# A change to a kernel

A Trainium2 kernel in Tile. Each change is traced through the code before it is run; then its result is given, and at the end why.

## The kernel

This version passes the check below. Parts that the changes do not touch are left out, as marked.

~~~python
from contextlib import ExitStack
import concourse.bass as bass
import concourse.tile as tile
from concourse import mybir
from concourse.bass import ds
from concourse.masks import make_identity
from concourse._compat import with_exitstack
F32 = mybir.dt.float32
I32 = mybir.dt.int32
BF16 = mybir.dt.bfloat16
AF = mybir.ActivationFunctionType
ALU = mybir.AluOpType
AX = mybir.AxisListType
ENG = mybir.EngineType
P = 128
D = 64
L = 3
T = 4
CH = T * P
BIG = 1.0e30
M_INIT = -1.0e20
NONE = 1.0e6
EPS = 1e-5
W = 32
BITS = 5
FAR = 2.0**100
GS = 4
LB = 4
FB = 3
@with_exitstack
def general_path(
    ctx: ExitStack,
    tc: tile.TileContext,
    x: bass.AP,
    src: bass.AP,
    dst: bass.AP,
    ea: bass.AP,
# ... lines 38 to 49 left out
):
    nc = tc.nc
    N = out.shape[0]
    NB = x.shape[0] // P
    NC = dst.shape[0]
    GS = 4
    groups = [(g, min(GS, NB - g)) for g in range(0, NB, GS)]
    J = -(-NC * NB // P)
    const = ctx.enter_context(tc.tile_pool(name="const", bufs=1))
    dram = ctx.enter_context(tc.tile_pool(name="dram", bufs=1, space=bass.MemoryType.DRAM))
    state = ctx.enter_context(tc.tile_pool(name="state", bufs=1))
    psum = ctx.enter_context(tc.tile_pool(name="psum", bufs=2, space=bass.MemoryType.PSUM))
    def ps(tag):
        return psum.tile([P, 512], F32, tag=tag, name=f"ps_{tag}")
    ident = const.tile([P, P], F32, name="ident")
    make_identity(nc, ident)
    wcat = const.tile([D, L, 3 * D], F32, name="wcat")
    bcat = const.tile([P, L, 3 * D], F32, name="bcat")
    for i, (w, b) in enumerate(((Wv, bv), (Wk, bk), (Ws, bs))):
        cols = slice(i * D, (i + 1) * D)
        nc.sync.dma_start(wcat[:, :, cols], w.rearrange("l i o -> i l o"))
        nc.scalar.dma_start(bcat[:, :, cols], b.partition_broadcast(P))
    wq = const.tile([D, L, D], F32, name="wq")
    nc.sync.dma_start(wq, Wq.rearrange("l i o -> i l o"))
    bqT = const.tile([D, L], F32, name="bqT")
    with nc.allow_non_contiguous_dma(reason="three columns"):
        nc.scalar.dma_start(bqT, bq.rearrange("l o -> o l"))
    we = const.tile([D, L, D], F32, name="we")
    nc.sync.dma_start(we, We.rearrange("l i o -> i l o"))
    ev = const.tile([P, L, D], F32, name="ev")
    nc.sync.dma_start(ev[D:P], We.rearrange("l i o -> i l o"))
    eq = const.tile([D, L, P], F32, name="eq")
# ... lines 82 to 87 left out
    gb = const.tile([P, L - 1, 2, D], F32, name="gb")
    nc.scalar.dma_start(gb[:, :, 0, :], gamma.partition_broadcast(P))
    nc.scalar.dma_start(gb[:, :, 1, :], beta.partition_broadcast(P))
    eps = const.tile([P, 1], F32, name="eps")
    nc.vector.memset(eps, EPS)
    src_sb = const.tile([P, NC * T], I32, name="src_sb")
    nc.scalar.dma_start(src_sb, src)
    y = state.tile([P, NB, D], F32, name="y")
    nc.sync.dma_start(y, x.rearrange("(b p) d -> p b d", p=P))
    sk = state.tile([P, NB, D], F32, name="sk")
    qq = state.tile([P, NB * P], F32, name="qq")
    acc = state.tile([P, NB * P], F32, name="acc")
    meta = state.tile([P, NB, 3], F32, name="meta")
    pairs = dram.tile([P * J, 2], I32, name="pairs")
    n_pairs = const.tile([1, 1], I32, name="n_pairs")
    with tc.tile_pool(name="plan", bufs=1) as plan:
        NK = -(-NC // P)
        rows = plan.tile([P, NK, CH], I32, name="rows")
        first = plan.tile([P, NK], F32, name="first")
        last = plan.tile([P, NK], F32, name="last")
# ... lines 108 to 115 left out
        base = plan.tile([P, NB], F32, name="base")
        nc.gpsimd.iota(base, pattern=[[P, NB]], base=0, channel_multiplier=0, allow_small_or_imprecise_dtypes=True)
        chunk = plan.tile([P, NK], F32, name="chunk")
        nc.gpsimd.iota(chunk, pattern=[[P, NK]], base=0, channel_multiplier=1, allow_small_or_imprecise_dtypes=True)
        c_lo = plan.tile([P, NK], F32, name="c_lo")
        nc.vector.tensor_scalar(c_lo, chunk, -NONE, None, ALU.add)
        c_hi = plan.tile([P, NK], F32, name="c_hi")
        nc.vector.tensor_scalar(c_hi, chunk, 1.0, None, ALU.add)
        p_lo, p_hi = ps("a"), ps("s")
        for k in range(NK):
            has = plan.tile([P, NB], F32, tag="has", bufs=2, name="has")
            nc.vector.tensor_scalar(has, base, first[:, k : k + 1], None, ALU.is_gt)
            nc.vector.scalar_tensor_tensor(has, base, last[:, k : k + 1], has, ALU.is_le, ALU.mult)
            for col, p in ((c_lo, p_lo), (c_hi, p_hi)):
                m = plan.tile([P, NB], F32, tag="m", bufs=4, name="m")
                nc.vector.tensor_scalar(m, has, col[:, k : k + 1], None, ALU.mult)
                nc.tensor.transpose(p[:NB, k * P : (k + 1) * P], m, ident)
        span = plan.tile([NB, 3], F32, name="span")
# ... lines 134 to 138 left out
        ones = plan.tile([NB, P], F32, name="ones")
        nc.vector.memset(ones, 1.0)
        spread = plan.tile([NB, 2, P], F32, name="spread")
        nc.vector.tensor_scalar(spread[:, 0, :], ones, span[:, 0:1], None, ALU.mult)
        nc.vector.tensor_scalar(spread[:, 1, :], ones, span[:, 2:3], None, ALU.mult)
        upto = plan.tile([NB, NB], F32, name="upto")
# ... lines 145 to 151 left out
        end = plan.tile([P, NB], F32, name="end")
        nc.vector.tensor_copy(end, p_end[:, :NB])
        shift = plan.tile([P, NB], F32, name="shift")
        nc.vector.tensor_copy(shift, p_first[:, :NB])
        step = plan.tile([P, NB], F32, name="step")
# ... lines 157 to 159 left out
        pair = plan.tile([P, J], F32, name="pair")
        nc.gpsimd.iota(pair, pattern=[[1, J]], base=0, channel_multiplier=J, allow_small_or_imprecise_dtypes=True)
        of_b = plan.tile([P, J], F32, name="of_b")
        nc.vector.memset(of_b, 0.0)
        of_c = plan.tile([P, J], F32, name="of_c")
        nc.vector.tensor_scalar(of_c, pair, shift[:, 0:1], None, ALU.add)
        for b in range(NB - 1):
            past = plan.tile([P, J], F32, tag="past", bufs=2, name="past")
# ... lines 168 to 170 left out
        both = plan.tile([P, J, 2], I32, name="both")
# ... lines 172 to 184 left out
    def norm(pool, t, i):
        stat = pool.tile([P, NB], F32, tag="stat", name="stat", bufs=2)
        sq = pool.tile([P, NB, D], F32, tag="sq", name="sq", bufs=1)
        nc.vector.tensor_reduce(stat, t, AX.X, ALU.add)
        nc.vector.tensor_scalar(stat, stat, 1.0 / D, None, ALU.mult)
        nc.vector.tensor_tensor(t, t, stat.unsqueeze(2).to_broadcast([P, NB, D]), ALU.subtract)
        nc.scalar.activation(sq, t, AF.Square)
        var = pool.tile([P, NB], F32, tag="stat", name="var", bufs=2)
        nc.vector.tensor_reduce(var, sq, AX.X, ALU.add)
        nc.scalar.activation(var, var, AF.Sqrt, bias=eps, scale=1.0 / D)
        nc.vector.reciprocal(var, var)
        nc.vector.tensor_tensor(t, t, var.unsqueeze(2).to_broadcast([P, NB, D]), ALU.mult)
        if i is not None:
            for k, op in ((0, ALU.mult), (1, ALU.add)):
                nc.vector.tensor_tensor(t, t, gb[:, i, k : k + 1, :].to_broadcast([P, NB, D]), op)
    for layer in range(L):
        table = dram.tile([NB * P, 2 * D], F32, name=f"table{layer}")
        with tc.tile_pool(name=f"node{layer}", bufs=2) as work:
            for g, n in groups:
# ... lines 204 to 206 left out
                xT = work.tile([D, GS * P], F32, name="xT")
# ... lines 208 to 210 left out
                qT = work.tile([D, GS * P], F32, name="qT")
# ... lines 212 to 215 left out
                kv = work.tile([P, GS, 2 * D], F32, name="kv")
# ... lines 217 to 234 left out
        with tc.tile_pool(name=f"ahead{layer}", bufs=1) as ahead, tc.tile_pool(name=f"edge{layer}", bufs=2) as work:
# ... lines 236 to 257 left out
            def attend(pipe, iv, loaded):
# ... lines 259 to 266 left out
                cur = work.tile([P, 3], F32, name="cur", bufs=3)
                nc.vector.tensor_copy(cur, meta[:, ds(b, 1), :])
                q = work.tile([P, P], F32, name="q", bufs=3)
# ... lines 270 to 273 left out
                featT = work.tile([P, CH], F32, name="featT")
# ... lines 275 to 277 left out
                score = work.tile([P, CH], F32, name="score")
                nc.vector.tensor_scalar(score, to, cur[:, 0:1], -BIG, ALU.not_equal, ALU.mult)
                new = work.tile([P, 2], F32, name="new", bufs=3)
# ... lines 281 to 290 left out
                neg = work.tile([P, 1], F32, name="neg", bufs=3)
                nc.vector.tensor_scalar(neg, new[:, 0:1], -1.0, None, ALU.mult)
                keep = work.tile([P, 1], F32, name="keep", bufs=3)
                nc.scalar.activation(keep, cur[:, 1:2], AF.Exp, bias=neg)
                total_p = work.tile([P, 1], F32, name="total_p", bufs=3)
                prob = work.tile([P, CH], F32, name="prob")
# ... lines 297 to 300 left out
                probT = work.tile([P, CH], F32, name="probT")
# ... lines 302 to 314 left out
        with tc.tile_pool(name=f"post{layer}", bufs=2) as work:
            inv = work.tile([P, NB], F32, name="inv", bufs=1)
            nc.vector.tensor_scalar(inv, meta[:, :, 2], 1.0e-30, None, ALU.max)
            nc.vector.reciprocal(inv, inv)
            for g, n in groups:
                w = work.tile([P, GS, P], F32, name="w")
# ... lines 321 to 329 left out
                wT = work.tile([P, GS * P], F32, name="wT")
# ... lines 331 to 345 left out
    with tc.tile_pool(name="end", bufs=1) as work:
        x0 = work.tile([P, NB, D], F32, name="x0")
        nc.sync.dma_start(x0, x.rearrange("(b p) d -> p b d", p=P))
        top = work.tile([P, NB], F32, name="top")
        nc.vector.tensor_reduce(top, y, AX.X, ALU.max)
        nc.vector.tensor_tensor(y, y, top.unsqueeze(2).to_broadcast([P, NB, D]), ALU.subtract)
        ex = work.tile([P, NB, D], F32, name="ex")
        nc.scalar.activation(ex, y, AF.Exp)
        lse = work.tile([P, NB], F32, name="lse")
# ... lines 355 to 384 left out
):
    nc = tc.nc
    N = out.shape[0]
    NB = x.shape[0] // P
    NC = dst.shape[0]
    NK = -(-NC // P)
    R = P + 2
    end = max(0, NB - 2)
    groups = [(g, min(GS, end - g)) for g in range(0, end, GS)] + [(end, NB - end)]
    done = []
    for g, n in groups:
        f = min(1.0, (g + n) * P / N)
        slack = 1.0 + 6.0 * (NC * CH * f * (1.0 - f)) ** 0.5 / CH
        done.append(min(NC, int(-(-f * NC // 1) + slack)))
    done[-1] = NC
    batches = [(c, min(LB, NC - c)) for c in range(0, NC, LB)]
    units = list(batches)
    if units[-1][1] > 1:
        c, m = units.pop()
        units += [(c, m - 1), (c + m - 1, 1)]
    unit_of = [(u, j) for u, (c, m) in enumerate(units) for j in range(m)]
    const = ctx.enter_context(tc.tile_pool(name="const", bufs=1))
    dram = ctx.enter_context(tc.tile_pool(name="dram", bufs=1, space=bass.MemoryType.DRAM))
    state = ctx.enter_context(tc.tile_pool(name="state", bufs=1))
    psum = ctx.enter_context(tc.tile_pool(name="psum", bufs=2, space=bass.MemoryType.PSUM))
    feats = ctx.enter_context(tc.tile_pool(name="feats", bufs=FB))
    tos = ctx.enter_context(tc.tile_pool(name="tos", bufs=3))
    turns = ctx.enter_context(tc.tile_pool(name="turns", bufs=1))
    ahead = ctx.enter_context(tc.tile_pool(name="ahead", bufs=3))
    work = ctx.enter_context(tc.tile_pool(name="work", bufs=2))
    small = ctx.enter_context(tc.tile_pool(name="small", bufs=3))
    nodes = ctx.enter_context(tc.tile_pool(name="nodes", bufs=2))
    def ps(tag):
        return psum.tile([P, 512], F32, tag=tag, name=f"ps_{tag}")
    xts = [x] + [dram.tile([NB * P, D], F32, name=f"x{i}") for i in range(1, L)]
    HEAD = FB * LB * T
    src_a = const.tile([P, HEAD], I32, name="src_a")
    nc.sync.dma_start(src_a, src[:, :HEAD])
    src_b = const.tile([P, NC * T], I32, name="src_b")
    loaded = {}
    def fetch(layer, k):
        c0, m = batches[k]
        feat = feats.tile([P, LB, T, 2 * D], F32, name="feat")
        nc.sync.dma_start(
            feat[:, :m, :, D:].rearrange("p c t d -> p (c t) d"),
            ea[c0 : c0 + m].rearrange("c (t p) d -> p (c t) d", p=P),
        )
        loaded[layer, k] = feat
    def gather(layer, k):
        c0, m = batches[k]
        feat = loaded[layer, k]
        index = src_a if (c0 + m) * T <= HEAD else src_b
        for c in range(m):
            for t in range(T):
                i = (c0 + c) * T + t
                nc.gpsimd.indirect_dma_start(
                    out=feat[:, c, t, :D],
                    out_offset=None,
                    in_=xts[layer][:, :],
                    in_offset=bass.IndirectOffsetOnAxis(ap=index[:, i : i + 1], axis=0),
                )
    ident = const.tile([P, P], F32, name="ident")
    make_identity(nc, ident)
    count = const.tile([P, 1], F32, name="count")
    nc.gpsimd.iota(count, pattern=[[0, 1]], base=0, channel_multiplier=1, allow_small_or_imprecise_dtypes=True)
    rows = [turns.tile([P, CH], I32, name="rows", bufs=NK) for k in range(NK)]
    for k in range(NK):
        n = min(P, NC - k * P)
        nc.sync.dma_start(rows[k][:n, :], dst[k * P : k * P + n, :])
    ke = const.tile([D, 2, L, D], F32, name="ke")
    nc.scalar.dma_start(ke[:, 0], Wk.rearrange("l i o -> i l o"))
    nc.scalar.dma_start(ke[:, 1], We.rearrange("l i o -> i l o"))
    wq = const.tile([D, L, D], F32, name="wq")
    nc.scalar.dma_start(wq, Wq.rearrange("l i o -> i l o"))
    bqT = const.tile([D, L], F32, name="bqT")
    bkT = const.tile([D, L], F32, name="bkT")
# ... lines 461 to 463 left out
    ws = const.tile([D, L, D], F32, name="ws")
    nc.scalar.dma_start(ws, Ws.rearrange("l i o -> i l o"))
    sb = const.tile([P, L, D], F32, name="sb")
    nc.scalar.dma_start(sb, bs.partition_broadcast(P))
    def rows_of(g, n):
        y = nodes.tile([P, GS, D], F32, name="xr")[:, :n]
        nc.sync.dma_start(y, x[g * P : (g + n) * P, :].rearrange("(j p) d -> p j d", p=P))
        return y
    early = [rows_of(g, n) for g, n in groups[:2]]
    for k in range(FB):
        fetch(0, k)
        gather(0, k)
    spans = dram.tile([NK * P, 2], F32, name="spans")
    places = dram.tile([NC, BITS + 1, CH], BF16, name="places")
    base = const.tile([1, NC], I32, name="base")
    ends = turns.tile([1, NC, 2], F32, name="ends")
    span = const.tile([P, NK, 2], F32, name="span")
    tables = [dram.tile([(NB + 1) * P, R], F32, name=f"part{h}") for h in range(2)]
    empty = const.tile([P, R], F32, name="empty")
    qq = state.tile([P, (NB + 1) * P], F32, name="qq")
    sk = state.tile([P, NB, D + 1], F32, name="sk")
    eps = const.tile([P, 1], F32, name="eps")
    def locate(k):
        n = min(P, NC - k * P)
        place = turns.tile([P, CH], F32, name="place")
        nc.vector.tensor_scalar(place[:n], rows[k][:n], float(N), span[:n, k, 0:1], ALU.min, ALU.subtract)
        bits = turns.tile([P, BITS + 1, CH], BF16, name="bits")
        nc.vector.memset(bits[:, BITS, :], 1.0)
        for b in reversed(range(BITS)):
            nc.vector.tensor_scalar(bits[:n, b, :], place[:n], 2.0**b, None, ALU.is_ge)
            if b:
                nc.vector.scalar_tensor_tensor(place[:n], bits[:n, b, :], -(2.0**b), place[:n], ALU.mult, ALU.add)
            yield
        nc.sync.dma_start(places[k * P : k * P + n], bits[:n])
    own = const.tile([P, 1], F32, name="own")
    nc.vector.tensor_copy(own, count)
    bit = const.tile([P, BITS + 1], F32, name="bit")
    for b in (6, 5) + tuple(reversed(range(BITS))):
        h = bit[:, min(b, BITS) : min(b, BITS) + 1]
        nc.vector.tensor_scalar(h, own, 2.0**b, None, ALU.is_ge)
        nc.vector.scalar_tensor_tensor(own, h, -(2.0**b), own, ALU.mult, ALU.add)
    nc.vector.tensor_reduce(bit[:, BITS:], bit[:, :BITS], AX.X, ALU.add)
    nc.vector.tensor_scalar(bit[:, BITS:], bit[:, BITS:], -1.0, None, ALU.mult)
    nc.vector.tensor_scalar(bit[:, :BITS], bit[:, :BITS], 2.0, -1.0, ALU.mult, ALU.add)
    code = const.tile([P, LB * (BITS + 1)], F32, name="code")
    nc.vector.memset(code, 0.0)
    for j in range(LB):
        nc.vector.tensor_copy(
            code[j * W : (j + 1) * W, j * (BITS + 1) : (j + 1) * (BITS + 1)], bit[j * W : (j + 1) * W, :]
        )
    pc = ps("a")
    nc.tensor.transpose(pc[: LB * (BITS + 1), :P], code, ident)
    codeT = const.tile([LB * (BITS + 1), P], BF16, name="codeT")
    nc.vector.tensor_scalar(codeT, pc[: LB * (BITS + 1), :P], FAR, None, ALU.mult)
    nc.vector.memset(eps, EPS)
    nc.vector.memset(empty, 0.0)
    nc.vector.memset(empty[:, P : P + 1], -M_INIT)
    nc.vector.memset(qq[:, NB * P :], 0.0)
    nc.vector.memset(span, 0.0)
    for k in range(NK):
        n = min(P, NC - k * P)
        nc.vector.tensor_reduce(span[:n, k, 0:1], rows[k][:n, :], AX.X, ALU.min)
        nc.vector.tensor_reduce(span[:n, k, 1:2], rows[k][:n, :], AX.X, ALU.max)
    nc.vector.tensor_scalar(span, span, float(N), None, ALU.min)
    nc.sync.dma_start(spans.rearrange("(k p) two -> p k two", p=P), span)
    nc.sync.dma_start(
        ends.rearrange("p c two -> p (c two)"), spans[:NC, :].rearrange("(o c) two -> o (c two)", o=1)
    )
    eq = const.tile([D, L, P], F32, name="eq")
    def widen(i):
        pw = ps("a")
        for h in range(2):
            nc.tensor.transpose(pw[:D, h * D : (h + 1) * D], ke[:, h, i, :], ident[:D, :D])
        nc.vector.tensor_copy(eq[:, i, :], pw[:D, :P])
    def judge():
        first, last = ends[:, :, 0], ends[:, :, 1]
        need = turns.tile([1, NC], F32, name="need")
        nc.vector.memset(need, 0.0)
        for (g, n), c in zip(groups, done):
            if c < NC:
                nc.vector.memset(need[:, c:], float((g + n) * P))
                yield
        have = turns.tile([1, NC], F32, name="have")
        nc.vector.memset(have, float((GS - 1) * P))
        for k in range(2, len(groups) + 1):
            nodes_ready = (groups[k][0] - 1) * P if k < len(groups) else NB * P
            nc.vector.memset(have[:, 6 + k - 2 :], float(nodes_ready))
            yield
        odd = turns.tile([1, 4, NC], F32, name="odd")
        nc.vector.memset(odd, 0.0)
        nc.vector.tensor_tensor(odd[:, 0, :], last, first, ALU.subtract)
        nc.vector.tensor_scalar(odd[:, 0, :], odd[:, 0, :], float(W), None, ALU.is_ge)
        yield
        if NC > 2:
            nc.vector.tensor_tensor(odd[:, 1, : NC - 2], last[:, : NC - 2], first[:, 2:], ALU.is_ge)
        nc.vector.tensor_tensor(odd[:, 2, :], need, first, ALU.is_gt)
        yield
        nc.vector.tensor_tensor(odd[:, 3, :], first, have, ALU.is_gt)
        worst = turns.tile([1, 1], F32, name="worst")
        nc.vector.tensor_reduce(worst, odd.rearrange("o k c -> o (k c)"), AX.X, ALU.max)
        nc.vector.tensor_copy(irregular, worst)
    ve = const.tile([P, L, D], F32, name="ve")
    bvb = const.tile([P, L, D], F32, name="bvb")
    gb = const.tile([P, L - 1, 2, D], F32, name="gb")
    def late():
        for g, n in groups + [(NB, 1)]:
            for h in range(2):
                nc.scalar.dma_start(
                    tables[h][g * P : (g + n) * P, :].rearrange("(b p) c -> p b c", p=P),
                    empty.unsqueeze(1).to_broadcast([P, n, R]),
                )
            if g == 0:
                nc.scalar.dma_start(src_b, src)
                nc.scalar.dma_start(ve[:D], Wv.rearrange("l i o -> i l o"))
                nc.scalar.dma_start(ve[D:P], We.rearrange("l i o -> i l o"))
                nc.scalar.dma_start(bvb, bv.partition_broadcast(P))
                nc.scalar.dma_start(gb[:, :, 0, :], gamma.partition_broadcast(P))
                nc.scalar.dma_start(gb[:, :, 1, :], beta.partition_broadcast(P))
            elif g // GS < L:
                widen(g // GS)
            yield
        for k in range(1, NK):
            yield from locate(k)
        yield from judge()
    def project(layer, g, n, y):
        pt = ps("a")
        for j in range(n):
            nc.tensor.transpose(pt[:D, j * P : (j + 1) * P], y[:, j, :], ident)
        xT = nodes.tile([D, GS * P], F32, name="xT")
        nc.vector.tensor_copy(xT[:, : n * P], pt[:D, : n * P])
        yield
        pq = ps("s")
        nc.tensor.matmul(pq[:D, : n * P], wq[:, layer, :], xT[:, : n * P], start=True, stop=True)
        qT = nodes.tile([D, GS * P], F32, name="qT")
        nc.scalar.activation(qT[:, : n * P], pq[:D, : n * P], AF.Identity, bias=bqT[:, layer : layer + 1])
        yield
        pe = ps("p")
        nc.tensor.matmul(pe[:, : n * P], eq[:, layer, :], qT[:, : n * P], start=True, stop=True)
        nc.scalar.activation(qq[:, g * P : (g + n) * P], pe[:, : n * P], AF.Copy, scale=D**-0.5)
        pk = ps("g")[:, : n * (D + 1)].rearrange("p (j c) -> p j c", j=n)
        for j in range(n):
            nc.tensor.matmul(pk[:, j, :D], xT[:, j * P : (j + 1) * P], ws[:, layer, :], start=True, stop=True)
            nc.tensor.matmul(
                pk[:, j, D:], qT[:, j * P : (j + 1) * P], bkT[:, layer : layer + 1], start=True, stop=True
            )
        nc.vector.tensor_tensor(
            sk[:, g : g + n, :D], pk[:, :, :D], sb[:, layer : layer + 1, :].to_broadcast([P, n, D]), ALU.add
        )
        nc.vector.tensor_scalar(sk[:, g : g + n, D], pk[:, :, D], D**-0.5, None, ALU.mult)
    def begin(g, n, y=None):
        if y is None:
            y = rows_of(g, n)
            yield
        yield from project(0, g, n, y)
    def norm(t, n, i):
        stat = small.tile([P, GS, nc.vector.BN_STATS_DIM], F32, name="stat")
        mv = small.tile([P, GS, nc.vector.BN_AGGR_DIM], F32, name="mv")
        for j in range(n):
            nc.vector.bn_stats(out=stat[:, j, :], in_=t[:, j, :])
        for j in range(n):
            nc.vector.bn_aggr(out=mv[:, j, :], in_=stat[:, j, :])
        dev = small.tile([P, GS], F32, name="dev")[:, :n]
        nc.scalar.activation(dev, mv[:, :n, 1], AF.Sqrt, bias=eps)
        yield
        nc.vector.reciprocal(dev, dev)
        for j in range(n):
            nc.vector.tensor_scalar(
                t[:, j, :], t[:, j, :], mv[:, j, 0:1], dev[:, j : j + 1], ALU.subtract, ALU.mult
            )
        if i is not None:
            for k, op in ((0, ALU.mult), (1, ALU.add)):
                nc.vector.tensor_tensor(t, t, gb[:, i, k : k + 1, :].to_broadcast([P, n, D]), op)
    def finish(layer, g, n):
        at_end = g + n == NB
        both = nodes.tile([P, 2, GS, R], F32, name="both")
        for h in range(2):
            nc.sync.dma_start(
                both[:, h, :n, :], tables[h][g * P : (g + n) * P, :].rearrange("(j p) c -> p j c", p=P)
            )
        xr = rows_of(g, n) if layer == L - 1 else None
        yield
        mm = small.tile([P, 2, GS], F32, name="mm")[:, :, :n]
        qb = sk[:, g : g + n, D].unsqueeze(1).to_broadcast([P, 2, n])
        nc.vector.tensor_tensor(mm, qb, both[:, :, :n, P], ALU.subtract)
        top = small.tile([P, GS], F32, name="top")[:, :n]
        nc.vector.tensor_tensor(top, mm[:, 0], mm[:, 1], ALU.max)
        nc.vector.tensor_tensor(mm, mm, top.unsqueeze(1).to_broadcast([P, 2, n]), ALU.subtract)
        nc.scalar.activation(mm, mm, AF.Exp)
        if at_end and layer < L - 1:
            nc.scalar.preload_act_table(AF.Sqrt)
        yield
        w = nodes.tile([P, 2, GS, P], F32, name="w")
        nc.vector.tensor_tensor(
            w[:, :, :n, :], both[:, :, :n, :P], mm.unsqueeze(3).to_broadcast([P, 2, n, P]), ALU.mult
        )
        nc.vector.tensor_tensor(w[:, 0, :n], w[:, 0, :n], w[:, 1, :n], ALU.add)
        yield
        pt = ps("a")
        for j in range(n):
            nc.tensor.transpose(pt[:, j * P : (j + 1) * P], w[:, 0, j, :], ident)
        wT = nodes.tile([P, GS * P], F32, name="wT")
        nc.scalar.copy(wT[:, : n * P], pt[:, : n * P])
        el = small.tile([P, 2, GS], F32, name="el")[:, :, :n]
        nc.vector.tensor_tensor(el, mm, both[:, :, :n, P + 1], ALU.mult)
        inv = small.tile([P, GS], F32, name="inv")
        has = small.tile([P, GS], F32, name="has")[:, :n]
        nc.vector.tensor_tensor(has, el[:, 0], el[:, 1], ALU.add)
        nc.vector.tensor_scalar(inv[:, :n], has, 1.0e-30, None, ALU.max)
        nc.vector.reciprocal(inv[:, :n], inv[:, :n])
        nc.vector.tensor_tensor(has, has, inv[:, :n], ALU.mult)
        vb = nodes.tile([P, GS, D], F32, name="vb")[:, :n]
        nc.vector.tensor_tensor(
            vb,
            bvb[:, layer : layer + 1, :].to_broadcast([P, n, D]),
            has.unsqueeze(2).to_broadcast([P, n, D]),
            ALU.mult,
        )
        nc.vector.tensor_tensor(vb, vb, sk[:, g : g + n, :D], ALU.add)
        yield
        po = ps("g")[:, : n * D].rearrange("p (j d) -> p j d", d=D)
        for j in range(n):
            nc.tensor.matmul(po[:, j, :], wT[:, j * P : (j + 1) * P], ve[:, layer, :], start=True, stop=True)
        y = nodes.tile([P, GS, D], F32, name="y")[:, :n]
        for j in range(n):
            nc.vector.scalar_tensor_tensor(
                y[:, j, :], po[:, j, :], inv[:, j : j + 1], vb[:, j, :], ALU.mult, ALU.add
            )
        nc.vector.tensor_scalar(y, y, 0.0, None, ALU.max)
        if layer < L - 1:
            yield from norm(y, n, layer)
            nc.sync.dma_start(
                xts[layer + 1][g * P : (g + n) * P, :].rearrange("(j p) d -> p j d", p=P), y
            )
            written.add((layer, g))
            yield
            yield from project(layer + 1, g, n, y)
            return
        top = small.tile([P, GS], F32, name="high")[:, :n]
        nc.vector.tensor_reduce(top, y, AX.X, ALU.max)
        nc.vector.tensor_tensor(y, y, top.unsqueeze(2).to_broadcast([P, n, D]), ALU.subtract)
        ex = nodes.tile([P, GS, D], F32, name="ex")[:, :n]
        nc.scalar.activation(ex, y, AF.Exp)
        if at_end:
            nc.scalar.preload_act_table(AF.Ln)
        nc.vector.tensor_tensor(y, y, xr, ALU.add)
        yield
        lse = small.tile([P, GS], F32, name="lse")
        nc.vector.tensor_reduce(lse[:, :n], ex, AX.X, ALU.add)
        nc.scalar.activation(lse[:, :n], lse[:, :n], AF.Ln)
        if at_end:
            nc.scalar.preload_act_table(AF.Sqrt)
        yield
        for j in range(n):
            nc.vector.tensor_scalar(y[:, j, :], y[:, j, :], lse[:, j : j + 1], None, ALU.subtract)
        yield from norm(y, n, None)
        full = min(n, N // P - g)
        if full:
            nc.sync.dma_start(out[g * P : (g + full) * P, :].rearrange("(j p) d -> p j d", p=P), y[:, :full])
        if full < n:
            nc.sync.dma_start(out[(g + full) * P :, :], y[: N - (g + full) * P, full, :])
    active = []
    written = set()
    def advance():
        for g in list(active):
            if next(g, active) is active:
                active.remove(g)
    class Unit:
        def __init__(self, layer, c, m):
            self.layer, self.c, self.m = layer, c, m
            self.b = []
            self.q = ahead.tile([P, LB, W], F32, name="q")
            self.to = tos.tile([LB * (BITS + 1), CH], BF16, name="to")
            nc.sync.dma_start(
                self.to[: m * (BITS + 1), :], places[c : c + m].rearrange("c b e -> (c b) e")
            )
        def ask(self, j):
            c = self.c + j
            b = nc.values_load(
                base[0:1, c : c + 1],
                engines=(ENG.SP,),
                min_val=0,
                max_val=NB * P,
                skip_runtime_bounds_check_because="the least of a chunk's nodes, NB*128 at most",
            )
            self.b.append(b)
            nc.sync.dma_start(self.q[:, j, :], qq[:, ds(b, W)])
        def feat(self, j):
            c = self.c + j
            return loaded[self.layer, c // LB][:, c % LB]
        def turn(self, j):
            if j == 0:
                self.featT = work.tile([P, LB, CH], F32, name="featT")
            pt = ps("a")
            for t in range(T):
                nc.tensor.transpose(pt[:, t * P : (t + 1) * P], self.feat(j)[:, t, :], ident)
            nc.scalar.copy(self.featT[:, j, :], pt)
        def mask(self):
            self.p_s = ps("s")
            k, n = self.m * (BITS + 1), self.m * W
            nc.tensor.matmul(self.p_s[:n], codeT[:k, :n], self.to[:k, :], start=True, stop=False)
        def scores(self):
            n = self.m * W
            for j in range(self.m):
                nc.tensor.matmul(
                    self.p_s[j * W : (j + 1) * W, :], self.q[:, j, :], self.featT[:, j, :], start=False, stop=True
                )
            self.part = work.tile([P, R], F32, name="part", bufs=4)
            top = small.tile([P, 1], F32, name="most")
            nc.vector.tensor_reduce(top[:n], self.p_s[:n], AX.X, ALU.max)
            neg = self.part[:n, P : P + 1]
            nc.vector.tensor_scalar(neg, top[:n], -1.0, -M_INIT, ALU.mult, ALU.min)
            self.prob = work.tile([P, CH], F32, name="prob")
            nc.scalar.activation(
                self.prob[:n], self.p_s[:n], AF.Exp, bias=neg, accum_out=self.part[:n, P + 1 : P + 2]
            )
        def weights(self):
            n = self.m * W
            p_t = ps("p").rearrange("p (t n) -> p t n", t=T)
            for t in range(T):
                nc.tensor.transpose(p_t[:, t, :n], self.prob[:n, t * P : (t + 1) * P], ident[:n, :n])
            self.probT = work.tile([P, T, P], F32, name="probT")
            nc.vector.tensor_copy(self.probT[:, :, :n], p_t[:, :, :n])
        def sums(self):
            p_g = ps("g")
            for t in range(T):
                for j in range(self.m):
                    nc.tensor.matmul(
                        p_g[j * W : (j + 1) * W, :P],
                        self.probT[:, t, j * W : (j + 1) * W],
                        self.feat(j)[:, t, :],
                        start=(t == 0),
                        stop=(t == T - 1),
                    )
            n = self.m * W
            nc.scalar.copy(self.part[:n, :P], p_g[:n, :P])
        def store(self):
            for j, b in enumerate(self.b):
                nc.sync.dma_start(
                    tables[(self.c + j) % 2][ds(b, W), :], self.part[j * W : (j + 1) * W, :]
                )
    widen(0)
    first = begin(*groups[0], early[0])
    next(first)
    rest = locate(0)
    next(rest), next(rest)
    next(first)
    next(rest), next(rest)
    for _ in first:
        pass
    for _ in rest:
        pass
    nc.vector.tensor_copy(base, ends[:, :, 0])
    active.append(begin(*groups[1], early[1]))
    active.append(late())
    advance()
    waiting = [begin(g, n) for g, n in groups[2:]]
    NQ = 3
    chunks = {}
    def ask(layer, c):
        u, j = unit_of[c]
        if j == 0:
            chunks[layer, u] = Unit(layer, *units[u])
        chunks[layer, u].ask(j)
    def begin_layer(layer):
        for c in range(NQ):
            ask(layer, c)
    begin_layer(0)
    for layer in range(L):
        todo = list(zip(done, groups))
        for i in range(NC):
            u, j = unit_of[i]
            if i % LB == 0 and i // LB >= 2:
                k = i // LB - 2 + FB
                if k < len(batches):
                    fetch(layer, k)
                    gather(layer, k)
                elif layer + 1 < L and k - len(batches) < FB:
                    fetch(layer + 1, k - len(batches))
            if i + NQ < NC:
                ask(layer, i + NQ)
            if i == NC - 1 and layer + 1 < L:
                begin_layer(layer + 1)
            ended = [None] + [
                chunks[layer, unit_of[i - k][0]] if i >= k and unit_of[i - k][0] != unit_of[i - k + 1][0] else None
                for k in (1, 2, 3)
            ]
# ... lines 850 to 854 left out
                ended[1].mask()
                ended[1].scores()
            this = chunks[layer, u]
            if i == NC - 1:
                if ended[2]:
                    ended[2].sums()
                if ended[1]:
                    ended[1].weights()
                this.mask()
            this.turn(j)
            if ended[3]:
                ended[3].store()
            while todo and todo[0][0] < NC and i >= sum(units[unit_of[todo[0][0] - 1][0]]) + 2:
                active.append(finish(layer, *todo.pop(0)[1]))
            if waiting:
                active.append(waiting.pop(0))
            advance()
            if i >= NC - 9:
# ... lines 873 to 881 left out
        this.store()
        while active:
            advance()
        while todo:
            active.append(finish(layer, *todo.pop(0)[1]))
        if layer + 1 < L:
            while not all((layer, g) in written for g, n in groups):
                advance()
            for k in range(FB):
                if (layer + 1, k) not in loaded:
                    fetch(layer + 1, k)
                gather(layer + 1, k)
        else:
            while active:
                advance()
def kernel_body(tc: tile.TileContext, *args):
    nc = tc.nc
    with tc.tile_pool(name="flag", bufs=1) as pool:
        irregular = pool.tile([1, 1], I32, name="irregular")
        with tc.manual_schedule(engines={ENG.PE, ENG.DVE, ENG.Activation, ENG.SP, ENG.Pool}):
            main_path(tc, *args, irregular)
        flag = nc.values_load(irregular[0:1, 0:1], min_val=0, max_val=1, skip_runtime_bounds_check_because="a comparison")
        with tc.If(flag > 0):
            general_path(tc, *args)
_W = ["Wq", "bq", "Wk", "bk", "Wv", "bv", "We", "Ws", "bs", "ln_gamma", "ln_beta"]
def kernel(**inputs):
# ... lines 908 to 910 left out
    x, src, dst, ea = (np.asarray(inputs[n]) for n in ("x", "src", "dst", "edge_attr_64"))
    N, E = x.shape[0], src.shape[0]
    NP, NC = -(-N // P) * P, -(-E // CH)
    EP = NC * CH
# ... lines 915 to 926 left out
    args = [nc.dram_tensor(n, a.shape, mybir.dt.from_np(a.dtype), kind="ExternalInput").ap() for n, a in arrays.items()]
    args.append(nc.dram_tensor("out_0", (N, D), F32, kind="ExternalOutput").ap())
# ... lines 929 to 933 left out
~~~

## The check

Each version is built for the chip and then run in the instruction-level simulator with its race detector on. The run must end, and the outputs must be finite and agree with the reference within bounds. A version can fail by a data race, a semaphore race, a deadlock, NaN or inf, wrong values, a read of memory that it has not written, or a refusal by the build. The simulator fills memory that was never written with NaN and refuses most reads of bytes that still belong to an earlier tile. Tile gives a tile its slot at its first write; tiles of one tag take their slots in the order in which the code first writes them, while other ready work may be reordered; a deadlock over slots is found when the kernel is built.

## Change 1, to the kernel above

~~~diff
--- before.py
+++ after.py
@@ -26,7 +26,10 @@
 FAR = 2.0**100
 GS = 4
 LB = 4
-FB = 3
+FB = 5
+KB = 8
+PAUSES = (0, 3, 4)
+LEAD = 3
 @with_exitstack
 def general_path(
     ctx: ExitStack,
@@ -407,6 +410,8 @@
     dram = ctx.enter_context(tc.tile_pool(name="dram", bufs=1, space=bass.MemoryType.DRAM))
     state = ctx.enter_context(tc.tile_pool(name="state", bufs=1))
     psum = ctx.enter_context(tc.tile_pool(name="psum", bufs=2, space=bass.MemoryType.PSUM))
+    inputs = ctx.enter_context(tc.tile_pool(name="inputs", bufs=2))
+    picks = ctx.enter_context(tc.tile_pool(name="picks", bufs=2))
     feats = ctx.enter_context(tc.tile_pool(name="feats", bufs=FB))
     tos = ctx.enter_context(tc.tile_pool(name="tos", bufs=3))
     turns = ctx.enter_context(tc.tile_pool(name="turns", bufs=1))
@@ -415,7 +420,11 @@
     small = ctx.enter_context(tc.tile_pool(name="small", bufs=3))
     nodes = ctx.enter_context(tc.tile_pool(name="nodes", bufs=2))
     def ps(tag):
-        return psum.tile([P, 512], F32, tag=tag, name=f"ps_{tag}")
+        return psum.tile([P, 512], F32, tag=tag, name=f"ps_{tag}", bufs=1 if tag in "gx" else 2)
+    xins = [inputs.tile([P, NB, D], F32, name="xin")]
+    start = inputs.tile([P, NB, D], F32, name="xin").rearrange("p b d -> p (b d)")
+    def picked(layer, k):
+        return batches[k][1] == LB and (layer or k >= LEAD)
     xts = [x] + [dram.tile([NB * P, D], F32, name=f"x{i}") for i in range(1, L)]
     HEAD = FB * LB * T
     src_a = const.tile([P, HEAD], I32, name="src_a")
@@ -436,6 +445,8 @@
         index = src_a if (c0 + m) * T <= HEAD else src_b
         for c in range(m):
             for t in range(T):
+                if c * T + t == LB * T - 1 and picked(layer, k):
+                    continue
                 i = (c0 + c) * T + t
                 nc.gpsimd.indirect_dma_start(
                     out=feat[:, c, t, :D],
@@ -447,7 +458,8 @@
     make_identity(nc, ident)
     count = const.tile([P, 1], F32, name="count")
     nc.gpsimd.iota(count, pattern=[[0, 1]], base=0, channel_multiplier=1, allow_small_or_imprecise_dtypes=True)
-    rows = [turns.tile([P, CH], I32, name="rows", bufs=NK) for k in range(NK)]
+    assert NK * CH + 2 * NC <= NB * D
+    rows = [start[:, k * CH : (k + 1) * CH].bitcast(I32) for k in range(NK)]
     for k in range(NK):
         n = min(P, NC - k * P)
         nc.sync.dma_start(rows[k][:n, :], dst[k * P : k * P + n, :])
@@ -469,10 +481,15 @@
         y = nodes.tile([P, GS, D], F32, name="xr")[:, :n]
         nc.sync.dma_start(y, x[g * P : (g + n) * P, :].rearrange("(j p) d -> p j d", p=P))
         return y
-    early = [rows_of(g, n) for g, n in groups[:2]]
+    def enter(b0, b1):
+        nc.sync.dma_start(xins[0][:, b0:b1], x[b0 * P : b1 * P, :].rearrange("(j p) d -> p j d", p=P))
+    enter(0, GS)
+    enter(GS, 2 * GS)
     for k in range(FB):
         fetch(0, k)
         gather(0, k)
+        if k == 1:
+            enter(2 * GS, NB)
     spans = dram.tile([NK * P, 2], F32, name="spans")
     places = dram.tile([NC, BITS + 1, CH], BF16, name="places")
     base = const.tile([1, NC], I32, name="base")
@@ -536,20 +553,22 @@
             nc.tensor.transpose(pw[:D, h * D : (h + 1) * D], ke[:, h, i, :], ident[:D, :D])
         nc.vector.tensor_copy(eq[:, i, :], pw[:D, :P])
     def judge():
+        for _ in range(8):
+            yield
         first, last = ends[:, :, 0], ends[:, :, 1]
-        need = turns.tile([1, NC], F32, name="need")
+        need = start[0:1, NK * CH : NK * CH + NC]
         nc.vector.memset(need, 0.0)
         for (g, n), c in zip(groups, done):
             if c < NC:
                 nc.vector.memset(need[:, c:], float((g + n) * P))
                 yield
-        have = turns.tile([1, NC], F32, name="have")
+        have = start[0:1, NK * CH + NC : NK * CH + 2 * NC]
         nc.vector.memset(have, float((GS - 1) * P))
         for k in range(2, len(groups) + 1):
             nodes_ready = (groups[k][0] - 1) * P if k < len(groups) else NB * P
             nc.vector.memset(have[:, 6 + k - 2 :], float(nodes_ready))
             yield
-        odd = turns.tile([1, 4, NC], F32, name="odd")
+        odd = turns.tile([1, 4, NC], BF16, name="odd")
         nc.vector.memset(odd, 0.0)
         nc.vector.tensor_tensor(odd[:, 0, :], last, first, ALU.subtract)
         nc.vector.tensor_scalar(odd[:, 0, :], odd[:, 0, :], float(W), None, ALU.is_ge)
@@ -565,6 +584,65 @@
     ve = const.tile([P, L, D], F32, name="ve")
     bvb = const.tile([P, L, D], F32, name="bvb")
     gb = const.tile([P, L - 1, 2, D], F32, name="gb")
+    NT = NC // LB
+    NH = -(-NB // KB)
+    steps = [P * 2**b for b in range((NB - 1).bit_length())]
+    LOW = KB.bit_length() - 1
+    assert NT <= P
+    key = const.tile([P, NT], F32, name="key")
+    keyT = const.tile([NT, P], F32, name="keyT")
+    which = const.tile([P, NT, KB], F32, name="which")
+    rank = const.tile([P, NH], F32, name="rank")
+    nc.gpsimd.iota(rank, pattern=[[P, NH]], base=0, channel_multiplier=1, allow_small_or_imprecise_dtypes=True)
+    def keys():
+        nc.scalar.dma_start(src_b, src)
+        yield
+        nc.vector.tensor_copy(key, src_b[:, LB * T - 1 : NT * LB * T : LB * T])
+        low = turns.tile([P, NT], F32, name="low")
+        h = turns.tile([P, 3, NT], F32, name="bits_of")
+        nc.vector.memset(low, 0.0)
+        for b in reversed(range(len(steps))):
+            nc.vector.tensor_scalar(h[:, 0], key, float(steps[b]), None, ALU.is_ge)
+            nc.vector.scalar_tensor_tensor(key, h[:, 0], -float(steps[b]), key, ALU.mult, ALU.add)
+            if b < LOW:
+                nc.vector.scalar_tensor_tensor(low, h[:, 0], 2.0**b, low, ALU.mult, ALU.add)
+            elif b == len(steps) - 1:
+                nc.vector.tensor_scalar(h[:, 1], h[:, 0], float(steps[b - LOW]), None, ALU.mult)
+            else:
+                nc.vector.scalar_tensor_tensor(h[:, 1], h[:, 0], float(steps[b - LOW]), h[:, 1], ALU.mult, ALU.add)
+            yield
+        if len(steps) > LOW:
+            nc.vector.tensor_tensor(key, key, h[:, 1], ALU.add)
+        for b in range(KB):
+            nc.vector.tensor_scalar(which[:, :, b], low, float(b), None, ALU.is_equal)
+        yield
+        pt = ps("p")
+        nc.tensor.transpose(pt[:NT, :P], key, ident)
+        nc.vector.tensor_copy(keyT, pt[:NT, :P])
+    def pick(layer, k):
+        pk = ps("p")
+        nc.tensor.matmul(pk[:, :P], ident[:NT, k : k + 1].to_broadcast([NT, P]), keyT, start=True, stop=True)
+        hot = picks.tile([P, NH, P], F32, name="hot", bufs=1)
+        for h in range(NH):
+            nc.vector.tensor_scalar(hot[:, h, :], pk[:, :P], rank[:, h : h + 1], None, ALU.is_equal)
+        yield
+        px = ps("x").rearrange("p (b d) -> p b d", b=KB)
+        for h in range(NH):
+            b0, b1 = h * KB, min((h + 1) * KB, NB)
+            nc.tensor.matmul(
+                px[:, : b1 - b0, :].rearrange("p b d -> p (b d)"),
+                hot[:, h, :],
+                xins[layer][:, b0:b1, :].rearrange("p b d -> p (b d)"),
+                start=(h == 0),
+                stop=(h == NH - 1),
+            )
+            if h in PAUSES:
+                yield
+        rows = picks.tile([P, KB, D], F32, name="rows_of_b", bufs=1)
+        nc.vector.tensor_tensor(rows, px, which[:, k, :].unsqueeze(2).to_broadcast([P, KB, D]), ALU.mult)
+        nc.vector.tensor_reduce(
+            loaded[layer, k][:, LB - 1, T - 1, :D], rows.rearrange("p b d -> p d b"), AX.X, ALU.add
+        )
     def late():
         for g, n in groups + [(NB, 1)]:
             for h in range(2):
@@ -573,7 +651,6 @@
                     empty.unsqueeze(1).to_broadcast([P, n, R]),
                 )
             if g == 0:
-                nc.scalar.dma_start(src_b, src)
                 nc.scalar.dma_start(ve[:D], Wv.rearrange("l i o -> i l o"))
                 nc.scalar.dma_start(ve[D:P], We.rearrange("l i o -> i l o"))
                 nc.scalar.dma_start(bvb, bv.partition_broadcast(P))
@@ -584,7 +661,6 @@
             yield
         for k in range(1, NK):
             yield from locate(k)
-        yield from judge()
     def project(layer, g, n, y):
         pt = ps("a")
         for j in range(n):
@@ -610,11 +686,8 @@
             sk[:, g : g + n, :D], pk[:, :, :D], sb[:, layer : layer + 1, :].to_broadcast([P, n, D]), ALU.add
         )
         nc.vector.tensor_scalar(sk[:, g : g + n, D], pk[:, :, D], D**-0.5, None, ALU.mult)
-    def begin(g, n, y=None):
-        if y is None:
-            y = rows_of(g, n)
-            yield
-        yield from project(0, g, n, y)
+    def begin(g, n):
+        yield from project(0, g, n, xins[0][:, g : g + n])
     def norm(t, n, i):
         stat = small.tile([P, GS, nc.vector.BN_STATS_DIM], F32, name="stat")
         mv = small.tile([P, GS, nc.vector.BN_AGGR_DIM], F32, name="mv")
@@ -652,7 +725,7 @@
         if at_end and layer < L - 1:
             nc.scalar.preload_act_table(AF.Sqrt)
         yield
-        w = nodes.tile([P, 2, GS, P], F32, name="w")
+        w = nodes.tile([P, 2, GS, P], F32, name="w", bufs=1)
         nc.vector.tensor_tensor(
             w[:, :, :n, :], both[:, :, :n, :P], mm.unsqueeze(3).to_broadcast([P, 2, n, P]), ALU.mult
         )
@@ -683,7 +756,12 @@
         po = ps("g")[:, : n * D].rearrange("p (j d) -> p j d", d=D)
         for j in range(n):
             nc.tensor.matmul(po[:, j, :], wT[:, j * P : (j + 1) * P], ve[:, layer, :], start=True, stop=True)
-        y = nodes.tile([P, GS, D], F32, name="y")[:, :n]
+        if layer < L - 1:
+            if g == 0:
+                xins.append(inputs.tile([P, NB, D], F32, name="xin"))
+            y = xins[layer + 1][:, g : g + n]
+        else:
+            y = nodes.tile([P, GS, D], F32, name="y")[:, :n]
         for j in range(n):
             nc.vector.scalar_tensor_tensor(
                 y[:, j, :], po[:, j, :], inv[:, j : j + 1], vb[:, j, :], ALU.mult, ALU.add
@@ -731,6 +809,7 @@
         def __init__(self, layer, c, m):
             self.layer, self.c, self.m = layer, c, m
             self.b = []
+            self.featT = []
             self.q = ahead.tile([P, LB, W], F32, name="q")
             self.to = tos.tile([LB * (BITS + 1), CH], BF16, name="to")
             nc.sync.dma_start(
@@ -751,12 +830,12 @@
             c = self.c + j
             return loaded[self.layer, c // LB][:, c % LB]
         def turn(self, j):
-            if j == 0:
-                self.featT = work.tile([P, LB, CH], F32, name="featT")
+            featT = work.tile([P, CH], F32, name="featT", bufs=LB + 2)
+            self.featT.append(featT)
             pt = ps("a")
             for t in range(T):
                 nc.tensor.transpose(pt[:, t * P : (t + 1) * P], self.feat(j)[:, t, :], ident)
-            nc.scalar.copy(self.featT[:, j, :], pt)
+            nc.scalar.copy(featT, pt)
         def mask(self):
             self.p_s = ps("s")
             k, n = self.m * (BITS + 1), self.m * W
@@ -765,7 +844,7 @@
             n = self.m * W
             for j in range(self.m):
                 nc.tensor.matmul(
-                    self.p_s[j * W : (j + 1) * W, :], self.q[:, j, :], self.featT[:, j, :], start=False, stop=True
+                    self.p_s[j * W : (j + 1) * W, :], self.q[:, j, :], self.featT[j], start=False, stop=True
                 )
             self.part = work.tile([P, R], F32, name="part", bufs=4)
             top = small.tile([P, 1], F32, name="most")
@@ -802,7 +881,7 @@
                     tables[(self.c + j) % 2][ds(b, W), :], self.part[j * W : (j + 1) * W, :]
                 )
     widen(0)
-    first = begin(*groups[0], early[0])
+    first = begin(*groups[0])
     next(first)
     rest = locate(0)
     next(rest), next(rest)
@@ -813,8 +892,10 @@
     for _ in rest:
         pass
     nc.vector.tensor_copy(base, ends[:, :, 0])
-    active.append(begin(*groups[1], early[1]))
+    active.append(begin(*groups[1]))
+    active.append(keys())
     active.append(late())
+    active.append(judge())
     advance()
     waiting = [begin(g, n) for g, n in groups[2:]]
     NQ = 3
@@ -828,10 +909,20 @@
         for c in range(NQ):
             ask(layer, c)
     begin_layer(0)
+    picking = []
+    def go_on():
+        for g in list(picking):
+            if next(g, picking) is picking:
+                picking.remove(g)
     for layer in range(L):
         todo = list(zip(done, groups))
+        if picked(layer, 0):
+            for _ in pick(layer, 0):
+                pass
         for i in range(NC):
             u, j = unit_of[i]
+            if i % LB == 1 and i // LB + 1 < len(batches) and picked(layer, i // LB + 1):
+                picking.append(pick(layer, i // LB + 1))
             if i % LB == 0 and i // LB >= 2:
                 k = i // LB - 2 + FB
                 if k < len(batches):
@@ -855,12 +946,14 @@
                 ended[1].mask()
                 ended[1].scores()
             this = chunks[layer, u]
+            assert not (picking and i == NC - 1)
             if i == NC - 1:
                 if ended[2]:
                     ended[2].sums()
                 if ended[1]:
                     ended[1].weights()
                 this.mask()
+            go_on()
             this.turn(j)
             if ended[3]:
                 ended[3].store()
~~~

### Trace

1. Hunks in order.
 - Constants: `FB` 3 to 5, plus `KB`, `PAUSES`, `LEAD`.
 - New pools `inputs` (2 slots, tag `xin`) and `picks`. PSUM tags `g` and `x` get one buffer, the others two. Adds `xins`, `start`, `picked`.
 - `gather` skips the last column of a picked batch.
 - `rows`, `need`, `have` become views of `start`. `enter` fills `xins[0]`.
 - `judge` gets eight yields and runs separately; `odd` becomes BF16.
 - `keys` and `pick` are new. The `src_b` load moves from `late` to `keys`.
 - `begin` reads `xins[0]`. `w` has one slot. `y` in `finish` is a slice of `xins[layer + 1]` when `layer < L - 1`.
 - `featT` becomes one tile per chunk, six slots.
 - The driver gains `picking`, `go_on` and an assertion.

2. Sizes. N and E are not printed. `PAUSES = (0, 3, 4)` fits NH = 5, so a trial size is N=5000, E=100000: NB=40, NC=196, NK=2, NT=49. Both assertions hold: 2*512 + 392 = 1416 <= 2560, and 49 <= 128. This size is an assumption and later counts depend on it.

3. PSUM. Tags a, s, p take two banks each, g and x one each: 8 banks of 2 KiB, exactly full. `ps("x")` is [P,512] fp32, one bank, viewed as 8 x 64. Can one `g` bank block? `sums` fills `p_g` and copies it out in the same call; `project` allocates `pk` and drains it with two vector instructions before it returns; `finish` drains `po` before its next yield. No holder keeps `g` across a yield, so the next user waits only on earlier instructions.

4. The x accumulation spans yields. `start=(h == 0)` clears the written bits of this bank only, as the Trainium skill says in its PSUM page. Other matmuls between the pauses go to other tags, hence other banks. With NB=40 every h writes all 512 columns; were NB not a multiple of 8, h=0 would still have written all of them first.

5. Key arithmetic. `steps` is 128 * (1, 2, 4, 8, 16, 32), LOW = 3. Take src = 128*21 + 5 = 2693. Bit 4 is taken and adds steps[1]=256 to `h[:, 1]`; bit 2 adds 4 to `low`; bit 0 adds 1. The residue is 5, low = 5, key = 5 + 256 = 261. `rank[p, 2]` is 256 + p, matched at p=5, h=2, and block 2*8+5 = 21 is right. `h[:, 1]` is first written at b=5 by a plain multiply, so no unwritten read occurs. All values are small integers, exact in fp32.

6. Selection. The stationary operand is column k of `ident` repeated 128 times, so `pk[m, e]` = keyT[k, e] for every m. `hot` is then one-hot over node partitions, and `hot.T @ xins` puts eight candidate rows on edge partition e. `which[:, k, :]` keeps the one at `low`, and the reduce over b writes D values. The slice `LB*T-1 : NT*LB*T : LB*T` reads index 16k+15, the same `i` that `gather` skips (c=3, t=3). `tensor_tensor` has a single PSUM input, which is legal. The padding of `src` is in left-out lines of `kernel`; the verdict does not rest on it.

7. Is the skipped column written before it is read? Layer 0, batch 3: `pick` is appended at i=9 and steps at 9 (hot), 10 (h=0), 11 (h=1..3), 12 (h=4), 13 (reduce). Its reader is `turn` of chunk 15 at i=15, so there is margin. Batches 0 to 2 are gathered in full through `LEAD`. In layers 1 and 2, batch 0 is picked before the i loop and its `fetch` has been issued by then. The last batch, 48, starts at i=189 and ends at 193, so the assertion at 195 holds. At i=13 the list holds the old generator first, so the old `rows_of_b` and x bank are finished before the new one reaches them; `hot` is likewise read out by i=12.

8. Are the keys ready? `keys` needs 1+6+1 yields, nine calls: one before the loop and i=0..7. The first `pick` is at i=9. `src_b` is also read by `gather(0, 5)` at i=8; its DMA is emitted on the first `advance()`. Batches 0..4 use `src_a`, whose width is 80 with FB=5.

9. Slots of `xin`. The first write to `start` is the `rows` DMA, before `enter(0, GS)`; so start, xins[0] take the two slots. The third tile, xins[1], needs a released slot, and `xins[0]` stays in use by picks throughout layer 0. So `start` must be dead before the first write of `y`. Could DVE be asked to write `y` before `judge` reads `have`, a cycle in one engine's order?

10. Counting. done[0]: f=0.1024, f*NC=20.07, giving 21 + 2.1, so 23. Chunk 22 is in the unit ending at 24, so `finish` is appended at i=26; its fifth call, at i=30, writes `y`. `judge` has 8 + 10 + 10 + 2 = 30 yields with 11 groups, so the 31st call reads `have`: one call before the loop plus i=0..29. That is i=29, one trip before 30. `judge` also stands ahead of `finish` in `active`. `rows[1]` is read by `locate(1)` after about 12 calls of `late`. No cycle at the trial size, but the margin is thin, and more groups or fewer chunks would lose it.

11. The fourth tile, xins[2], is first written in `finish(1, 0)`. It takes the slot of xins[0], whose last readers were picks of layer 0. `xins[1]` keeps the other slot through the picks of layer 1. Are its rows complete by then? Normalisation is in place before `written.add`, and the driver loops until all groups are in `written`.

12. `w` with one slot: call 3 writes it, call 4 transposes it. Groups are appended at different i (186 and 194 for the two before the last), and the last only after `while active`. The older one frees it first.

13. `featT`: four tiles live per unit, `scores` of the ended unit precedes `this.turn`, so six slots suffice. `feats` slot of batch 0 is reused at i=8, after `sums` at i=6.

14. `odd` in BF16: differences up to 256 are exact and larger ones stay above 32, so `is_ge` keeps its truth. The reduce is a max into fp32. `need` and `have` begin at column 1024 of `start`, past both `rows`. Removing the `rows_of` yield only makes `qq` earlier.

15. SBUF at the trial size, approximate KiB: const 17, state 31, inputs 20, picks 5, feats 40, tos 3, turns 12, ahead 2, work 22, small 1, nodes 33. That is about 186 against 208. A larger NB costs 1284 bytes per block for `qq`, `sk` and the two `xin` slots, and more for `hot`.

16. Weighing. No fault was found. The riskiest new access is the first write of xins[1] into the memory of `start`. It is closed by the eight-yield `judge` reaching `nc.vector.tensor_tensor(odd[:, 3, :], first, have, ALU.is_gt)` one trip earlier. If the real size differs, a slot deadlock is the likeliest failure, then space. The forecast is a pass.

Verdict before the run: it passes the check (chance of passing: 77 in 100).

### Result

The version passed the check. It also gave the right result on a Trainium2 chip.

## Why change 1 passed

A near version deadlocked:

~~~text
DeadlockException: Deadlock detected!
Tile xin_517 (needed by I-2483, InstTensorScalarPtr from kernel.py::763) is waiting for a slot of tag 'xin' (without tag= or offset=, a tile's tag is its name) of pool 'inputs' (bufs=2); all of that tag's slots are held by xin_100, xin_99.
If the tiles on a line above must be live at the same time, raise bufs= for their tag or give some of them another tag.
  line 1020, in kernel: with tile.TileContext(nc) as tc:
~~~

From that version to this one:

~~~diff
--- before.py
+++ after.py
@@ -554,4 +554,6 @@
         nc.vector.tensor_copy(eq[:, i, :], pw[:D, :P])
     def judge():
+        for _ in range(8):
+            yield
         first, last = ends[:, :, 0], ends[:, :, 1]
         need = start[0:1, NK * CH : NK * CH + NC]
@@ -660,5 +662,4 @@
         for k in range(1, NK):
             yield from locate(k)
-        yield from judge()
     def project(layer, g, n, y):
         pt = ps("a")
@@ -757,4 +758,6 @@
             nc.tensor.matmul(po[:, j, :], wT[:, j * P : (j + 1) * P], ve[:, layer, :], start=True, stop=True)
         if layer < L - 1:
+            if g == 0:
+                xins.append(inputs.tile([P, NB, D], F32, name="xin"))
             y = xins[layer + 1][:, g : g + n]
         else:
@@ -893,4 +896,5 @@
     active.append(keys())
     active.append(late())
+    active.append(judge())
     advance()
     waiting = [begin(g, n) for g, n in groups[2:]]
@@ -913,6 +917,4 @@
     for layer in range(L):
         todo = list(zip(done, groups))
-        if layer + 1 < L:
-            xins.append(inputs.tile([P, NB, D], F32, name="xin"))
         if picked(layer, 0):
             for _ in pick(layer, 0):
~~~

The third `xin` tile is first written by `y` in `finish(0, 0)`. Both slots are held by then: `start`, whose bytes carry `need` and `have`, and `xins[0]`, which picks read through layer 0. So `start` must have its last read earlier in the Vector engine's order.

The passing version appends `judge()` to `active` by itself. At the assumed N=5000, E=100000 it has 8 + 10 + 10 + 2 = 30 yields. Its 31st call, at i=29, makes the last read of `have`, and `y` is written at i=30.

The near version ran `yield from judge()` at the end of `late`. That is 12 + 5 yields in `late`, then 22 in `judge`, so the read came on call 40, at i=38, eight trips after `y`. The separate `active.append(judge())` is the repair; the eight added yields only delay the read. The `inputs.tile` call that moved into `finish` changes nothing here, since a slot is taken at the first write. Its message fits: `xin_517`, needed by an `InstTensorScalarPtr`, waits while `xin_100` and `xin_99` hold both slots. The holders have adjacent numbers, as `xins[0]` and `start` are created on adjacent lines, and counting from the hunk header at line 757 puts line 763 at the `scalar_tensor_tensor` into `y`.

The rule comes from the message and the stated slot rule: a tile's first write needs a free slot. That the later read cannot be moved ahead is read from `tc.manual_schedule`, which names the Vector engine. The near version gave no program, so nothing of it reached a chip.

The trace in hindsight. The forecast was right. Steps 9 and 10 decided it: they asked whether the Vector engine must write `y` before `judge` reads `have`, and counted i=29 against i=30. Recounting gives the same: 11 groups, `done[0]` = 23, `finish` appended at i=26, its fifth call at i=30.

The result settles, for the size actually run, the slot doubt of step 10 and whether the tiles fit, though not the figure of 186 KiB in step 15. All trip counts rest on the size assumed in step 2. Step 13 also rests on left-out driver lines for when `scores` and `sums` run, and step 6 leaves the padding of `src` unseen. The losses step 10 predicts for other sizes are not run.

To carry over. When scratch views borrow a slot that a later tile of the same tag must take, count the generator calls to the last read of the borrowed bytes and to the later tile's first write, in the order the engine receives them.
